# Layer-0 eviction of the first two steps in a raw-semaphore DLRM/CIN kernel whose first two steps run in column halves

A Trainium2 kernel in raw Bass, reviewed for correctness before it was run.

## The reference

~~~python
import numpy as np
import jax
import jax.numpy as jnp
def _softmax(x, axis=-1):
    return jax.nn.softmax(x, axis=axis)
def _gelu(x):
    return jax.nn.gelu(x, approximate=True)
def _silu(x):
    return jax.nn.silu(x)
def _sigmoid(x):
    return jax.nn.sigmoid(x)
def _layernorm(x, axis=-1, eps=1e-05):
    m = jnp.mean(x, axis=axis, keepdims=True)
    v = jnp.var(x, axis=axis, keepdims=True)
    return (x - m) / jnp.sqrt(v + eps)
def _scatter_add(tgt, idx, src, axis=0):
    return tgt.at[idx].add(src)
def _segment_sum(src, seg, n):
    return jax.ops.segment_sum(src, seg, n)
kernel_name = 'mk_dlrm_tower_d1_rec_r8_418a2e'
def setup_inputs(seed: int=0):
    np.random.seed(seed)
    _w = jnp.asarray
    def _rec_inputs():
        import jax
        import jax.numpy as jnp
        _tk = jax.random.key(seed)
        dense_ctx = jax.random.normal(jax.random.fold_in(_tk, 190), (2048, 16), jnp.float32)
        ids = jnp.stack([jax.random.randint(jax.random.fold_in(_tk, 200 + f), (2048,), 0, v, jnp.int32) for f, v in enumerate([1000, 125000, 12500, 1000, 1000, 1250, 125000, 125000, 12500, 1000, 125000, 12500, 1250, 12500, 1250, 125000, 1250, 12500, 1000, 1250, 1000, 1000, 12500, 125000, 12500, 12500, 125000, 1000, 12500, 1250, 1000, 1250])], axis=1)
        tbl_0 = 0.05 * jax.random.normal(jax.random.fold_in(_tk, 500 + 0), (1000, 16), jnp.float32)
        tbl_1 = 0.05 * jax.random.normal(jax.random.fold_in(_tk, 500 + 1), (125000, 16), jnp.float32)
        tbl_2 = 0.05 * jax.random.normal(jax.random.fold_in(_tk, 500 + 2), (12500, 16), jnp.float32)
        tbl_3 = 0.05 * jax.random.normal(jax.random.fold_in(_tk, 500 + 3), (1000, 16), jnp.float32)
        tbl_4 = 0.05 * jax.random.normal(jax.random.fold_in(_tk, 500 + 4), (1000, 16), jnp.float32)
        tbl_5 = 0.05 * jax.random.normal(jax.random.fold_in(_tk, 500 + 5), (1250, 16), jnp.float32)
        tbl_6 = 0.05 * jax.random.normal(jax.random.fold_in(_tk, 500 + 6), (125000, 16), jnp.float32)
        tbl_7 = 0.05 * jax.random.normal(jax.random.fold_in(_tk, 500 + 7), (125000, 16), jnp.float32)
        tbl_8 = 0.05 * jax.random.normal(jax.random.fold_in(_tk, 500 + 8), (12500, 16), jnp.float32)
        tbl_9 = 0.05 * jax.random.normal(jax.random.fold_in(_tk, 500 + 9), (1000, 16), jnp.float32)
        tbl_10 = 0.05 * jax.random.normal(jax.random.fold_in(_tk, 500 + 10), (125000, 16), jnp.float32)
        tbl_11 = 0.05 * jax.random.normal(jax.random.fold_in(_tk, 500 + 11), (12500, 16), jnp.float32)
        tbl_12 = 0.05 * jax.random.normal(jax.random.fold_in(_tk, 500 + 12), (1250, 16), jnp.float32)
        tbl_13 = 0.05 * jax.random.normal(jax.random.fold_in(_tk, 500 + 13), (12500, 16), jnp.float32)
        tbl_14 = 0.05 * jax.random.normal(jax.random.fold_in(_tk, 500 + 14), (1250, 16), jnp.float32)
        tbl_15 = 0.05 * jax.random.normal(jax.random.fold_in(_tk, 500 + 15), (125000, 16), jnp.float32)
        tbl_16 = 0.05 * jax.random.normal(jax.random.fold_in(_tk, 500 + 16), (1250, 16), jnp.float32)
        tbl_17 = 0.05 * jax.random.normal(jax.random.fold_in(_tk, 500 + 17), (12500, 16), jnp.float32)
        tbl_18 = 0.05 * jax.random.normal(jax.random.fold_in(_tk, 500 + 18), (1000, 16), jnp.float32)
        tbl_19 = 0.05 * jax.random.normal(jax.random.fold_in(_tk, 500 + 19), (1250, 16), jnp.float32)
        tbl_20 = 0.05 * jax.random.normal(jax.random.fold_in(_tk, 500 + 20), (1000, 16), jnp.float32)
        tbl_21 = 0.05 * jax.random.normal(jax.random.fold_in(_tk, 500 + 21), (1000, 16), jnp.float32)
        tbl_22 = 0.05 * jax.random.normal(jax.random.fold_in(_tk, 500 + 22), (12500, 16), jnp.float32)
        tbl_23 = 0.05 * jax.random.normal(jax.random.fold_in(_tk, 500 + 23), (125000, 16), jnp.float32)
        tbl_24 = 0.05 * jax.random.normal(jax.random.fold_in(_tk, 500 + 24), (12500, 16), jnp.float32)
        tbl_25 = 0.05 * jax.random.normal(jax.random.fold_in(_tk, 500 + 25), (12500, 16), jnp.float32)
        tbl_26 = 0.05 * jax.random.normal(jax.random.fold_in(_tk, 500 + 26), (125000, 16), jnp.float32)
        tbl_27 = 0.05 * jax.random.normal(jax.random.fold_in(_tk, 500 + 27), (1000, 16), jnp.float32)
        tbl_28 = 0.05 * jax.random.normal(jax.random.fold_in(_tk, 500 + 28), (12500, 16), jnp.float32)
        tbl_29 = 0.05 * jax.random.normal(jax.random.fold_in(_tk, 500 + 29), (1250, 16), jnp.float32)
        tbl_30 = 0.05 * jax.random.normal(jax.random.fold_in(_tk, 500 + 30), (1000, 16), jnp.float32)
        tbl_31 = 0.05 * jax.random.normal(jax.random.fold_in(_tk, 500 + 31), (1250, 16), jnp.float32)
        _rk = jax.random.fold_in(_tk, 7)
        W_top1 = 0.0693375 * jax.random.normal(jax.random.fold_in(_tk, 801), (208, 512), jnp.float32)
        W_top2 = 0.0441942 * jax.random.normal(jax.random.fold_in(_tk, 802), (512, 256), jnp.float32)
        W_top3 = 0.0625 * jax.random.normal(jax.random.fold_in(_tk, 803), (256, 1), jnp.float32)
        b_top1 = jnp.zeros((512,), jnp.float32)
        b_top2 = jnp.zeros((256,), jnp.float32)
        return (dense_ctx, ids, tbl_0, tbl_1, tbl_2, tbl_3, tbl_4, tbl_5, tbl_6, tbl_7, tbl_8, tbl_9, tbl_10, tbl_11, tbl_12, tbl_13, tbl_14, tbl_15, tbl_16, tbl_17, tbl_18, tbl_19, tbl_20, tbl_21, tbl_22, tbl_23, tbl_24, tbl_25, tbl_26, tbl_27, tbl_28, tbl_29, tbl_30, tbl_31, W_top1, b_top1, W_top2, b_top2, W_top3)
    dense_ctx, ids, tbl_0, tbl_1, tbl_2, tbl_3, tbl_4, tbl_5, tbl_6, tbl_7, tbl_8, tbl_9, tbl_10, tbl_11, tbl_12, tbl_13, tbl_14, tbl_15, tbl_16, tbl_17, tbl_18, tbl_19, tbl_20, tbl_21, tbl_22, tbl_23, tbl_24, tbl_25, tbl_26, tbl_27, tbl_28, tbl_29, tbl_30, tbl_31, W_top1, b_top1, W_top2, b_top2, W_top3 = _rec_inputs()
    def _L0_rec_setup():
        import jax, jax.numpy as jnp
        import numpy as np
        B, M, D = (2048, 32, 16)
        LAYERS = [64, 64, 64]
        key = jax.random.key(seed)
        ks = jax.random.split(key, 4)
        inp = {'embeddings': jax.random.normal(ks[0], (B, M, D), dtype=jnp.float32)}
        hk_1 = M
        for i, hk in enumerate(LAYERS):
            scale = (2.0 / (M * hk_1 + hk)) ** 0.5
            inp[f'W{i}'] = jax.random.normal(ks[i + 1], (M, hk_1, hk), dtype=jnp.float32) * scale
            hk_1 = hk
        return inp
    _L0_rec_all = _L0_rec_setup()
    _L0_rec_in = {k: v for k, v in _L0_rec_all.items() if k in ('W0', 'W1', 'W2')}
    del _L0_rec_all
    return {'dense_ctx': dense_ctx, 'ids': ids, 'tbl_0': tbl_0, 'tbl_1': tbl_1, 'tbl_2': tbl_2, 'tbl_3': tbl_3, 'tbl_4': tbl_4, 'tbl_5': tbl_5, 'tbl_6': tbl_6, 'tbl_7': tbl_7, 'tbl_8': tbl_8, 'tbl_9': tbl_9, 'tbl_10': tbl_10, 'tbl_11': tbl_11, 'tbl_12': tbl_12, 'tbl_13': tbl_13, 'tbl_14': tbl_14, 'tbl_15': tbl_15, 'tbl_16': tbl_16, 'tbl_17': tbl_17, 'tbl_18': tbl_18, 'tbl_19': tbl_19, 'tbl_20': tbl_20, 'tbl_21': tbl_21, 'tbl_22': tbl_22, 'tbl_23': tbl_23, 'tbl_24': tbl_24, 'tbl_25': tbl_25, 'tbl_26': tbl_26, 'tbl_27': tbl_27, 'tbl_28': tbl_28, 'tbl_29': tbl_29, 'tbl_30': tbl_30, 'tbl_31': tbl_31, 'W_top1': W_top1, 'b_top1': b_top1, 'W_top2': W_top2, 'b_top2': b_top2, 'W_top3': W_top3, 'L0_rec_W0': _L0_rec_in['W0'], 'L0_rec_W1': _L0_rec_in['W1'], 'L0_rec_W2': _L0_rec_in['W2']}
def reference(dense_ctx, ids, tbl_0, tbl_1, tbl_2, tbl_3, tbl_4, tbl_5, tbl_6, tbl_7, tbl_8, tbl_9, tbl_10, tbl_11, tbl_12, tbl_13, tbl_14, tbl_15, tbl_16, tbl_17, tbl_18, tbl_19, tbl_20, tbl_21, tbl_22, tbl_23, tbl_24, tbl_25, tbl_26, tbl_27, tbl_28, tbl_29, tbl_30, tbl_31, W_top1, b_top1, W_top2, b_top2, W_top3, L0_rec_W0, L0_rec_W1, L0_rec_W2):
    import jax
    import jax.numpy as jnp
    def _L0_rec_ref(embeddings, W0, W1, W2):
        import jax, jax.numpy as jnp
        import numpy as np
        B, M, D = (2048, 32, 16)
        LAYERS = [64, 64, 64]
        x0 = embeddings
        xk = x0
        outs = []
        for W in (W0, W1, W2):
            xk = jax.nn.relu(jnp.einsum('bmd,bhd,mhk->bkd', x0, xk, W))
            outs.append(jnp.sum(xk, axis=2))
        return jnp.concatenate(outs, axis=1)
    e = jnp.stack([tbl_0[ids[:, 0]], tbl_1[ids[:, 1]], tbl_2[ids[:, 2]], tbl_3[ids[:, 3]], tbl_4[ids[:, 4]], tbl_5[ids[:, 5]], tbl_6[ids[:, 6]], tbl_7[ids[:, 7]], tbl_8[ids[:, 8]], tbl_9[ids[:, 9]], tbl_10[ids[:, 10]], tbl_11[ids[:, 11]], tbl_12[ids[:, 12]], tbl_13[ids[:, 13]], tbl_14[ids[:, 14]], tbl_15[ids[:, 15]], tbl_16[ids[:, 16]], tbl_17[ids[:, 17]], tbl_18[ids[:, 18]], tbl_19[ids[:, 19]], tbl_20[ids[:, 20]], tbl_21[ids[:, 21]], tbl_22[ids[:, 22]], tbl_23[ids[:, 23]], tbl_24[ids[:, 24]], tbl_25[ids[:, 25]], tbl_26[ids[:, 26]], tbl_27[ids[:, 27]], tbl_28[ids[:, 28]], tbl_29[ids[:, 29]], tbl_30[ids[:, 30]], tbl_31[ids[:, 31]]], axis=1)
    z = _L0_rec_ref(e, L0_rec_W0, L0_rec_W1, L0_rec_W2)
    z = z.reshape(z.shape[0], -1)
    h = jnp.concatenate([z, dense_ctx], axis=1)
    h = jnp.maximum(h @ W_top1 + b_top1, 0.0)
    h = jnp.maximum(h @ W_top2 + b_top2, 0.0)
    y = h @ W_top3
    return y
_drawn_inputs = setup_inputs
def setup_inputs(seed=0):
    import zlib
    import numpy as np
    out = dict(_drawn_inputs(seed))
    spreads = {'b_top1': (0.0, 2.0), 'b_top2': (0.0, 0.8)}
    factors = {'tbl_0': 8.0,
     'tbl_1': 8.0,
     'tbl_2': 8.0,
     'tbl_3': 8.0,
     'tbl_4': 8.0,
     'tbl_5': 8.0,
     'tbl_6': 8.0,
     'tbl_7': 8.0,
     'tbl_8': 8.0,
     'tbl_9': 8.0,
     'tbl_10': 8.0,
     'tbl_11': 8.0,
     'tbl_12': 8.0,
     'tbl_13': 8.0,
     'tbl_14': 8.0,
     'tbl_15': 8.0,
     'tbl_16': 8.0,
     'tbl_17': 8.0,
     'tbl_18': 8.0,
     'tbl_19': 8.0,
     'tbl_20': 8.0,
     'tbl_21': 8.0,
     'tbl_22': 8.0,
     'tbl_23': 8.0,
     'tbl_24': 8.0,
     'tbl_25': 8.0,
     'tbl_26': 8.0,
     'tbl_27': 8.0,
     'tbl_28': 8.0,
     'tbl_29': 8.0,
     'tbl_30': 8.0,
     'tbl_31': 8.0,
     'L0_rec_W0': 3.591,
     'L0_rec_W1': 8.0,
     'L0_rec_W2': 8.0,
     'dense_ctx': 7.664}
    for name, (base, spread) in spreads.items():
        noise = np.random.default_rng([zlib.crc32(name.encode()), seed]).standard_normal(out[name].shape)
        drawn = base * np.exp(spread * noise) if base else spread * noise
        out[name] = jnp.asarray(drawn.astype(out[name].dtype))
    for name, factor in factors.items():
        out[name] = (out[name] * factor).astype(out[name].dtype)
    return out
~~~

## The kernel before

This version failed with a data race:

~~~text
PsumBankConflict: PSUM bank conflict (core 0): PE WRITE(acc0) and the earlier Activation READ(acc0) both use PSUM bank 0, partitions 0-31, and nothing orders them: the earlier instruction is Activation instruction #17 and engine PE is only synchronized with Activation instructions through #15. Two engines may not access one 2048-byte PSUM bank within the same 32-partition quadrant at the same time, reads included and whether or not their bytes overlap (here partitions 0-63 on Activation and 0-63 on PE): the bank is one single-ported RAM per partition and the hardware does not arbitrate. On trn2 the NEFF runs to completion and NRT reports TRAINIUM_NC_ERROR_TYPE_PSUM_COLLISION (NRT_EXEC_COMPLETED_WITH_ERR, code 1004), a colliding read can return corrupted data and a colliding Activation or DVE write is mostly dropped; measured for every pairing of a PE write, an Activation read or write and a DVE read or write in one block, clean across quadrants and across banks. Order the two with a semaphore wait, or put them on different banks. (neuron-cc's scheduler fences such pairs, in a pass concourse does not run; Tile serializes the accesses to each PSUM bank.)
Prior Instruction I-2732 : ACT Activation out=[dt.float32@xa_set+65536:[[1024, 64], [1, 256]]] in=[dt.float32@acc0_set:[[512, 64], [1, 256]], 0, 1, 0] func=ActivationFunctionType.Relu 
[cut]
~~~

~~~python
from contextlib import ExitStack
import concourse.bass as bass
from concourse import mybir
import numpy as np
ALU = mybir.AluOpType
ACT = mybir.ActivationFunctionType
AX_X = mybir.AxisListType.X
F32 = mybir.dt.float32
I32 = mybir.dt.int32
P = 128
FIELDS = 32
DIM = 16
K = 64
BATCH = 2048
Q = P // FIELDS
SB = 64
STEPS = BATCH // SB
COLS = SB * DIM
BLK = COLS // 2
XI = COLS // Q // DIM
TILES = BATCH // P
C0 = 5
CP = C0 - 1
CL = FIELDS * K // P
NT = CL // 2
NA = CP
POOL_CHUNK = NT - 1
CD = CL - 1
RING = 10
SP_QUADS, ACT_QUADS = (0, 1), (2, 3)
ALL_QUADS = 0, 2, 1, 3
H1, H2 = 512, 256
DENSE = 16
TOP = K + DENSE
GROUPS_L1 = [(0, 3), (3, 2), (5, 2), (8, 3), (11, 3), (14, 2)]
GROUPS_L2 = [(0, 2), (2, 3), (5, 2), (8, 3), (11, 1), (12, 2), (14, 2)]
GROUPS_LAST = [(0, 2), (2, 3), (5, 2), (8, 3), (11, 1), (12, 2), (14, 1), (15, 1)]
A_USED = CD - (NT - NA)
POOL_AFTER_L1, POOL_AFTER_L2 = 9, 11
POOL_AFTER_L1_OF_0, POOL_AFTER_L2_OF_0 = 4, 14
L0_AFTER = 3
L0_OF_1_AFTER = 10, 13
L0_OF_2_AFTER = 7
GATHERED_BEFORE, THEN = 44, 4
MLP1_AFTER, MLP2_AFTER, MLP3_AFTER = 5, 5, 13
BUSY_BETWEEN, BUSY_BEHIND = 2, 4
BUSY_AT_END = 2, 1
LATE_MLP1_AFTER, LATE_MLP2_AFTER, LATE_MLP3_AFTER = 4, 15, 6
def gathers_before(s):
    return min(GATHERED_BEFORE + XI * s, XI * STEPS)
def sums_by_act(s):
    return s % 2 == 1 and s >= 5
def stored(s):
    return 32 * (s + 3)
def l0_by_dve(s):
    return min(2 * CP * (s + 1), 5 * CP)
def l0_by_pool(s):
    return CP * (s - 1) - CP // 2
def of_block(x, b):
    return x.rearrange("p (h b n) -> p b h n", h=2, b=2)[:, b]
def halves(acc):
    return acc.rearrange("p (h n) -> p h n", h=2)
def dve_slot(c):
    return c if c < POOL_CHUNK else c - 1
def dve_from(s, layer):
    if layer == 1:
        return max(0, 2 * CD * s - CD)
    return min(2 * CD * (s + 1), 2 * CD * STEPS - CD)
def pool_from(s, layer):
    if layer == 1:
        return max(0, 2 * s - 1)
    return min(2 * s + 2, 2 * STEPS - 1)
def build_kernel(nc, ids, table, first_row, dense_t, w0_mh, w0_hm, w1, w2, w_top1, b_top1, w_top2,
                 b_top2, w_top3, scratch, y):
    with ExitStack() as ctx:
        def sb(name, shape, dt=F32):
            return ctx.enter_context(nc.sbuf_tensor(name, shape, dt))
        def psum(name, shape, dt=F32):
            return ctx.enter_context(nc.psum_tensor(name, shape, dt))
        def sem(name):
            return ctx.enter_context(nc.semaphore(name))
        ids_s = sb("ids_s", [P, STEPS * XI], I32)
        first_s = sb("first_s", [P, 1], I32)
        x_rows = sb("x_rows", [P, 2, XI * DIM])
        spread = sb("spread", [P, 3, NT, COLS])
        q_tile = sb("q_tile", [P, COLS])
        p_dve = sb("p_dve", [P, RING, COLS])
        p_pool = sb("p_pool", [P, COLS])
        x_s = sb("x_s", [P, 2, COLS])
        p_l0 = sb("p_l0", [P, C0, COLS])
        out_l = sb("out_l", [P, 3, BLK])
        z = sb("z", [P, 2, 3, 2, SB // 2])
        z_all = sb("z_all", [P, 2, P])
        h1 = sb("h1", [P, H1 // P, P])
        h2 = sb("h2", [P, H2 // P, P])
        y_row = sb("y_row", [1, P])
        w0_b = sb("w0_b", [P, CP, K])
        w0_s = sb("w0_s", [P, C0, K])
        w1_s = sb("w1_s", [P, CL, K])
        w2_s = sb("w2_s", [P, CL, K])
        wt1 = sb("wt1", [P, 2, H1])
        wt2 = sb("wt2", [P, H1 // P, H2])
        wt3 = sb("wt3", [P, H2 // P])
        bt1 = sb("bt1", [P, H1 // P])
        bt2 = sb("bt2", [P, H2 // P])
        acc0 = psum("acc0", [P, BLK])
        acc1 = [psum(f"acc1_{u}", [P, BLK]) for u in range(2)]
        acc2 = psum("acc2", [P, BLK])
        xa = psum("xa", [P, COLS])
        xb = psum("xb", [P, COLS])
        ids_loaded = sem("ids_loaded")
        ids_rest_loaded = sem("ids_rest_loaded")
        w_loaded = sem("w_loaded")
        ids_ready = sem("ids_ready")
        w0_ready = sem("w0_ready")
        gathered = [sem(f"gathered{u}") for u in range(2)]
        x_stored = sem("x_stored")
        q_loaded = sem("q_loaded")
        half_gathered = [[sem(f"half{b}_of_step{s}_gathered") for b in range(2)] for s in range(2)]
        half_q_loaded = [[sem(f"half{b}_of_step{s}_q_loaded") for b in range(2)] for s in range(2)]
        half_a_loaded = [[sem(f"half{b}_of_step{s}_a_loaded") for b in range(2)] for s in range(2)]
        a_loaded = [sem(f"a_loaded{u}") for u in range(3)]
        b_loaded = [sem(f"b_loaded{u}") for u in range(3)]
        l0_made = sem("l0_made")
        l0_made_by_dve = sem("l0_made_by_dve")
        squares_made = sem("squares_made")
        l0_used = sem("l0_used")
        dve_made = sem("dve_made")
        dve_used = sem("dve_used")
        pool_made = sem("pool_made")
        pool_used = sem("pool_used")
        x1s_ready = sem("x1s_ready")
        x2s_ready = sem("x2s_ready")
        x1a_ready = sem("x1a_ready")
        x1b_ready = sem("x1b_ready")
        x2a_ready = sem("x2a_ready")
        x2b_ready = sem("x2b_ready")
        out_ready = [sem(f"out{n}_ready") for n in range(3)]
        z_made = [sem(f"z{n}_made") for n in range(3)]
        z_moved = sem("z_moved")
        dense_loaded = sem("dense_loaded")
        mlp_made = sem("mlp_made")
        mlp_done = sem("mlp_done")
        y_stored = sem("y_stored")
        CONSTS = [
            (w0_s[:, 0:CP, :], w0_mh[0:CP * P].rearrange("(c p) k -> p c k", p=P)),
            (w0_b[:], w0_hm.rearrange("(c p) k -> p c k", p=P)),
            (w0_s[0:FIELDS, CP, :], w0_mh[CP * P:]),
            (w1_s[:], w1.rearrange("(c p) k -> p c k", p=P)),
            (w2_s[:], w2.rearrange("(c p) k -> p c k", p=P)),
            (wt2[:], w_top2.rearrange("(c p) n -> p c n", p=P)),
            (wt3[:], w_top3), (bt1[:], b_top1), (bt2[:], b_top2),
            (wt1[:, 0, :], w_top1[0:P]), (wt1[0:TOP, 1, :], w_top1[P:]),
        ]
        LOADED = 16 * len(CONSTS)
        FIRST_IDS = 2 * XI
        block = ctx.enter_context(nc.Block())
        def store_half_by(engine, s, b):
            engine.wait_ge(half_gathered[s][b], 16 * XI // 2)
            n = XI // 2 * DIM
            for first in 0, FIELDS:
                dst = scratch[s, first:first + FIELDS, b * BLK:(b + 1) * BLK].rearrange(
                    "m (j n) -> m j n", j=Q)
                engine.dma_start(dst, x_rows[:, s, b * n:(b + 1) * n]).then_inc(x_stored, 16)
        def load_tiles_by(engine, s, first_tile, n, quads, signal):
            for q in quads:
                o = Q * first_tile + q + 1
                first = scratch[s, o:o + 1, :]
                src = bass.AP(first.tensor, first.offset, [[COLS, FIELDS], [Q * COLS, n], [1, COLS]])
                engine.dma_start(spread[q * FIELDS:(q + 1) * FIELDS, s % 3, first_tile:first_tile + n, :],
                                 src).then_inc(signal, 16)
        def load_half_by(engine, s, b, quads):
            cols = slice(b * BLK, (b + 1) * BLK)
            for q in quads:
                engine.dma_start(q_tile[q * FIELDS:(q + 1) * FIELDS, cols],
                                 scratch[s, 0:FIELDS, cols]).then_inc(half_q_loaded[s][b], 16)
            for i, n, signal in ((0, NA, half_a_loaded[s][0]),) if b == 0 else \
                    ((0, NA // 2, half_a_loaded[s][1]), (NA // 2, NA - NA // 2, a_loaded[s])):
                for q in quads:
                    o = Q * i + q + 1
                    first = scratch[s, o:o + 1, cols]
                    src = bass.AP(first.tensor, first.offset, [[COLS, FIELDS], [Q * COLS, n], [1, BLK]])
                    engine.dma_start(spread[q * FIELDS:(q + 1) * FIELDS, s, i:i + n, cols],
                                     src).then_inc(signal, 16)
        @block.sync
        def _(sp):
            def store_x(s):
                sp.wait_ge(gathered[s % 2], 16 * XI * (s // 2))
                for first in 0, FIELDS:
                    dst = scratch[s, first:first + FIELDS, :].rearrange("m (j n) -> (m j) n", j=Q)
                    sp.dma_start(dst, x_rows[:, s % 2, :]).then_inc(x_stored, 16)
            def load_half(s, b, quads):
                load_half_by(sp, s, b, quads)
            def load_a(s):
                if s >= 3:
                    sp.wait_ge(dve_made, dve_from(s - 3, 2) + A_USED)
                sp.wait_ge(x_stored, stored(s))
                load_tiles_by(sp, s, 0, NA, ALL_QUADS, a_loaded[s % 3])
            def load_b(s, quads):
                if s >= 3:
                    sp.wait_ge(dve_made, dve_from(s - 3, 2) + CD)
                    sp.wait_ge(pool_made, pool_from(s - 3, 2) + 1)
                load_tiles_by(sp, s, NA, NT - NA, quads, b_loaded[s % 3])
            def q_is_free(s):
                if s >= 1:
                    sp.wait_ge(l0_made_by_dve, l0_by_dve(s - 1))
                    sp.wait_ge(squares_made, 2 * s)
                if s >= 3:
                    sp.wait_ge(l0_made, l0_by_pool(s - 1))
            def load_q(s):
                q_is_free(s)
                for q in ALL_QUADS:
                    sp.dma_start(q_tile[q * FIELDS:(q + 1) * FIELDS, :],
                                 scratch[s, 0:FIELDS, :]).then_inc(q_loaded, 16)
            sp.dma_start(ids_s[:, 0:FIRST_IDS], ids[:, 0:FIRST_IDS]).then_inc(ids_loaded, 16)
            sp.dma_start(first_s[:], first_row).then_inc(ids_loaded, 16)
            sp.dma_start(ids_s[:, FIRST_IDS:], ids[:, FIRST_IDS:]).then_inc(ids_rest_loaded, 16)
            for dst, src in CONSTS:
                sp.dma_start(dst, src).then_inc(w_loaded, 16)
            for b in range(2):
                store_half_by(sp, 0, b)
                sp.wait_ge(x_stored, 32 * (b + 1))
                load_half(0, b, SP_QUADS)
            load_b(0, SP_QUADS)
            store_half_by(sp, 1, 0)
            sp.wait_ge(x_stored, 96)
            q_is_free(1)
            load_half(1, 0, ALL_QUADS)
            sp.wait_ge(x_stored, 128)
            load_half(1, 1, SP_QUADS)
            load_b(1, SP_QUADS)
            store_x(2)
            sp.wait_ge(x_stored, stored(2))
            load_q(2)
            load_a(2)
            for s in range(2, STEPS):
                load_b(s, ALL_QUADS)
                if s + 1 < STEPS:
                    store_x(s + 1)
                    load_a(s + 1)
                    load_q(s + 1)
        @block.gpsimd
        def _(pool):
            def gather(n):
                s, i = divmod(n, XI)
                if n == 0:
                    pool.wait_ge(ids_ready, 1)
                if n == FIRST_IDS:
                    pool.wait_ge(ids_ready, 2)
                if i == 0 and s >= 2:
                    pool.wait_ge(x_stored, stored(s - 2) if s >= 4 else 64 * (s - 1))
                nc.gpsimd.indirect_dma_start(
                    out=x_rows[:, s % 2, i * DIM:(i + 1) * DIM], out_offset=None, in_=table,
                    in_offset=bass.IndirectOffsetOnAxis(ap=ids_s[:, n:n + 1], axis=0),
                ).then_inc(half_gathered[s][i * 2 // XI] if s < 2 else gathered[s % 2], 16)
            def first_layer_products(s):
                pool.wait_ge(q_loaded, 16 * Q * (s - 1))
                pool.wait_ge(a_loaded[s % 3], 16 * Q * (s // 3 + 1))
                pool.wait_ge(l0_used, 2 * s)
                q = q_tile[:].rearrange("p (o n) -> p o n", o=1).broadcast_to([P, 2, COLS])
                for c in (0, 2) if s > 2 else (2,):
                    nc.gpsimd.tensor_tensor(p_l0[:, c:c + 2, :], spread[:, s % 3, c:c + 2, :],
                                            q, ALU.mult).then_inc(l0_made, 2)
            def product(s, layer):
                n = pool_from(s, layer)
                pool.wait_ge(x1s_ready if layer == 1 else x2s_ready, s + 1)
                if layer == 1:
                    pool.wait_ge(b_loaded[s % 3], 16 * Q * (s // 3 + 1))
                if n > 0:
                    pool.wait_ge(pool_used, n)
                nc.gpsimd.tensor_tensor(p_pool[:], spread[:, s % 3, POOL_CHUNK, :], x_s[:, layer - 1, :],
                                        ALU.mult).then_inc(pool_made, 1)
            def gathers(first, end):
                for n in range(min(first, XI * STEPS), min(end, XI * STEPS)):
                    gather(n)
            gathers(0, 3 * XI)
            product(0, 1)
            gathers(3 * XI, 3 * XI + THEN)
            product(1, 1)
            gathers(3 * XI + THEN, gathers_before(1))
            for s in range(1, STEPS):
                n = gathers_before(s)
                if s + 1 < STEPS:
                    first_layer_products(s + 1)
                if s > 1:
                    gathers(n, n + THEN)
                product(s - 1, 2)
                gathers(n + THEN if s > 1 else n, n + 2 * THEN if s > 1 else n + THEN)
                if s + 1 < STEPS:
                    product(s + 1, 1)
                gathers(n + 2 * THEN if s > 1 else n + THEN, n + XI)
            product(STEPS - 1, 2)
        @block.scalar
        def _(act):
            def relu_a(acc, signal):
                for b in range(2):
                    for to in 0, K:
                        last = nc.scalar.activation(of_block(xa[to:to + K, :], b),
                                                    halves(acc[b * K:(b + 1) * K, :]), ACT.Relu)
                last.then_inc(signal, 1)
            def half_relu_a(acc, h):
                for b in range(2):
                    for to in 0, K:
                        last = nc.scalar.activation(of_block(xa[to:to + K, :], b)[:, h],
                                                    halves(acc[b * K:(b + 1) * K, :])[:, h], ACT.Relu)
                return last
            def relu_b(acc, signal):
                for b in range(2):
                    lo, hi = acc[b * K:b * K + FIELDS, :], acc[b * K + FIELDS:(b + 1) * K, :]
                    for q in range(Q):
                        last = nc.scalar.activation(of_block(xb[q * FIELDS:(q + 1) * FIELDS, :], b),
                                                    halves(hi if q % 2 == 0 else lo), ACT.Relu)
                last.then_inc(signal, 1)
            def relu_s(acc, layer, signal):
                for b in range(2):
                    for to in 0, K:
                        last = nc.scalar.activation(of_block(x_s[to:to + K, layer - 1, :], b),
                                                    halves(acc[b * K:(b + 1) * K, :]), ACT.Relu)
                last.then_inc(signal, 1)
            def squares(s):
                act.wait_ge(q_loaded, 16 * Q * (s - 1))
                act.wait_ge(l0_used, 2 * s)
                nc.scalar.activation(p_l0[0:FIELDS, CP, :], q_tile[0:FIELDS, :],
                                     ACT.Square).then_inc(squares_made, 2)
            def half_squares(s, b):
                act.wait_ge(half_q_loaded[s][b], 16 * Q)
                if s > 0:
                    act.wait_ge(l0_used, 2 * s)
                cols = slice(b * BLK, (b + 1) * BLK)
                nc.scalar.activation(p_l0[0:FIELDS, CP, cols], q_tile[0:FIELDS, cols],
                                     ACT.Square).then_inc(squares_made, 1)
            def x1_a(s):
                if s == 1:
                    act.wait_ge(dve_made, POOL_CHUNK)
                if s >= 2:
                    act.wait_ge(dve_made, dve_from(s - 2, 2) + POOL_CHUNK)
                if s < 2:
                    for h in range(2):
                        act.wait_ge(l0_used, 2 * s + h + 1)
                        last = half_relu_a(acc0, h)
                    last.then_inc(x1a_ready, 1)
                else:
                    act.wait_ge(l0_used, 2 * (s + 1))
                    relu_a(acc0, x1a_ready)
            def x1_s(s):
                if s > 0:
                    act.wait_ge(pool_made, pool_from(s - 1, 1) + 1)
                relu_s(acc0, 1, x1s_ready)
            def out_0(s):
                if s > 0:
                    act.wait_ge(z_made[0], s)
                nc.scalar.activation(out_l[:, 0, :], acc0[:], ACT.Relu).then_inc(out_ready[0], 1)
            def sums_0(s, part):
                act.wait_ge(out_ready[0], s + 1)
                for i in range(part * SB // 4, (part + 1) * SB // 4):
                    cols = out_l[:, 0, i * DIM:(i + 1) * DIM]
                    last = nc.scalar.activation(cols, cols, ACT.Relu,
                                                accum_out=z[:, s // 2 % 2, 0, 1, i:i + 1])
                if part == 1:
                    last.then_inc(z_made[0], 1)
            def x1_b(s):
                if s == 1:
                    act.wait_ge(dve_made, CD)
                if s >= 2:
                    act.wait_ge(dve_made, dve_from(s - 2, 2) + CD)
                relu_b(acc0, x1b_ready)
            def x2_a(s):
                act.wait_ge(dve_used, dve_from(s, 1) + CD)
                if s == 0:
                    act.wait_ge(pool_used, 1)
                if s + 1 < STEPS:
                    act.wait_ge(dve_made, dve_from(s + 1, 1) + POOL_CHUNK)
                else:
                    act.wait_ge(dve_made, dve_from(s - 1, 2) + POOL_CHUNK)
                relu_a(acc1[s % 2], x2a_ready)
            def x2_b(s):
                if s + 1 < STEPS:
                    act.wait_ge(dve_made, dve_from(s + 1, 1) + CD)
                else:
                    act.wait_ge(dve_made, dve_from(s - 1, 2) + CD)
                relu_b(acc1[s % 2], x2b_ready)
            def x2_s(s):
                if s > 0:
                    act.wait_ge(pool_made, pool_from(s - 1, 2) + 1)
                relu_s(acc1[s % 2], 2, x2s_ready)
            def out_1(s):
                if s > 0:
                    act.wait_ge(z_made[1], s)
                nc.scalar.activation(out_l[:, 1, :], acc1[s % 2][:], ACT.Relu).then_inc(out_ready[1], 1)
            def out_2(s):
                act.wait_ge(dve_used, dve_from(s, 2) + CD)
                if s > 0:
                    act.wait_ge(z_made[2], s)
                nc.scalar.activation(out_l[:, 2, :], acc2[:], ACT.Relu).then_inc(out_ready[2], 1)
            def move_sums(t, to, k, n):
                to_cols = z_all[to:to + K, k, :].rearrange("p (u h b i) -> p b u h i", u=2, h=2, b=2)
                for b in range(2):
                    last = nc.scalar.activation(
                        to_cols[:, b], z[b * K:(b + 1) * K, t % 2, n].rearrange("p u (h i) -> p u h i", h=2),
                        ACT.Copy)
                return last
            def move_z01(t):
                act.wait_ge(z_made[0], 2 * (t + 1))
                move_sums(t, 0, 0, 0)
                act.wait_ge(z_made[1], 2 * (t + 1))
                move_sums(t, K, 0, 1)
            def move_z2(t):
                act.wait_ge(z_made[2], 2 * (t + 1))
                move_sums(t, 0, 1, 2).then_inc(z_moved, 1)
            def load_dense(t):
                act.dma_start(z_all[K:TOP, 1, :], dense_t[:, t * P:(t + 1) * P]).then_inc(dense_loaded, 16)
            def mlp1(t):
                act.wait_ge(mlp_made, 3 * t + 1)
                for n in range(H1 // P):
                    last = nc.scalar.activation(h1[:, n, :], acc0[:, n * P:(n + 1) * P], ACT.Relu,
                                                bias=bt1[:, n:n + 1])
                last.then_inc(mlp_done, 1)
                if t + 1 < TILES:
                    load_dense(t + 1)
            def mlp2(t):
                act.wait_ge(mlp_made, 3 * t + 2)
                for n in range(H2 // P):
                    last = nc.scalar.activation(h2[:, n, :], acc0[:, n * P:(n + 1) * P], ACT.Relu,
                                                bias=bt2[:, n:n + 1])
                last.then_inc(mlp_done, 1)
            def mlp3(t):
                act.wait_ge(mlp_made, 3 * t + 3)
                if t > 0:
                    act.wait_ge(y_stored, 16 * t)
                nc.scalar.activation(y_row[:], acc0[0:1, 0:P], ACT.Copy).then_inc(mlp_done, 1)
                act.wait_ge(mlp_done, 3 * t + 3)
                act.dma_start(y[:, t * P:(t + 1) * P], y_row[:]).then_inc(y_stored, 16)
            load_dense(0)
            for b in range(2):
                act.wait_ge(x_stored, 32 * (b + 1))
                load_half_by(act, 0, b, ACT_QUADS)
                if b == 1:
                    load_tiles_by(act, 0, NA, NT - NA, ACT_QUADS, b_loaded[0])
                half_squares(0, b)
            act.wait_ge(w_loaded, LOADED)
            x1_a(0)
            x1_s(0)
            out_0(0)
            for s in range(STEPS):
                t = s // 2 - 2
                even = s % 2 == 0
                x1_b(s)
                if s >= 2:
                    out_2(s - 2)
                if s >= 1:
                    x2_a(s - 1)
                if sums_by_act(s):
                    sums_0(s, 0)
                if s == 0:
                    store_half_by(act, 1, 1)
                    half_squares(1, 0)
                    act.wait_ge(x_stored, 128)
                    load_half_by(act, 1, 1, ACT_QUADS)
                    load_tiles_by(act, 1, NA, NT - NA, ACT_QUADS, b_loaded[1])
                    half_squares(1, 1)
                if s > 1 and s + 1 < STEPS:
                    squares(s + 1)
                if t >= 0 and even:
                    mlp1(t)
                if t >= 0 and not even:
                    mlp2(t)
                if sums_by_act(s):
                    sums_0(s, 1)
                if s == STEPS - 1:
                    move_z01(TILES - 2)
                    move_z2(TILES - 2)
                if s >= 1:
                    x2_b(s - 1)
                if s == 1:
                    squares(2)
                if t >= 0 and not even:
                    mlp3(t)
                if s >= 1:
                    x2_s(s - 1)
                    out_1(s - 1)
                if s % 2 == 1 and 3 <= s < STEPS - 1:
                    move_z01(s // 2 - 1)
                    move_z2(s // 2 - 1)
                if s + 1 < STEPS:
                    x1_a(s + 1)
                    x1_s(s + 1)
                    out_0(s + 1)
            x2_a(STEPS - 1)
            mlp1(TILES - 2)
            out_2(STEPS - 2)
            x2_b(STEPS - 1)
            mlp2(TILES - 2)
            x2_s(STEPS - 1)
            out_1(STEPS - 1)
            mlp3(TILES - 2)
            move_z01(TILES - 1)
            out_2(STEPS - 1)
            move_z2(TILES - 1)
            mlp1(TILES - 1)
            mlp2(TILES - 1)
            mlp3(TILES - 1)
            act.wait_ge(y_stored, 16 * TILES)
        @block.vector
        def _(dve):
            def over(x, n):
                return x.rearrange("p (o n) -> p o n", o=1).broadcast_to([P, n, x.shape[1]])
            def products(s, layer, c, n):
                i = dve_from(s, layer) + dve_slot(c)
                if i + n > RING:
                    dve.wait_ge(dve_used, i + n - RING)
                to, tile = i % RING, c % NT
                x = xa if c < NT else xb
                nc.vector.tensor_tensor(p_dve[:, to:to + n, :], spread[:, s % 3, tile:tile + n, :],
                                        over(x[:], n), ALU.mult).then_inc(dve_made, n)
            def layer1(s, c, n):
                if c == 0:
                    dve.wait_ge(x1a_ready, s + 1)
                    dve.wait_ge(a_loaded[s % 3], 16 * Q * (s // 3 + 1))
                if c <= NA < c + n:
                    dve.wait_ge(b_loaded[s % 3], 16 * Q * (s // 3 + 1))
                if c == NT:
                    dve.wait_ge(x1b_ready, s + 1)
                products(s, 1, c, n)
            def layer2(s, c, n):
                if c == 0:
                    dve.wait_ge(x2a_ready, s + 1)
                if c == NT:
                    dve.wait_ge(x2b_ready, s + 1)
                products(s, 2, c, n)
            def sums(s, n):
                if s % 2 == 0 and s >= 4:
                    dve.wait_ge(z_moved, s // 2 - 1)
                dve.wait_ge(out_ready[n], s + 1)
                nc.vector.reduce_sum(z[:, s // 2 % 2, n, s % 2, :],
                                     out_l[:, n, :].rearrange("p (i d) -> p i d", d=DIM),
                                     AX_X).then_inc(z_made[n], 1)
            def first_layer_half(s, b, first, n):
                dve.wait_ge(half_q_loaded[s][b], 16 * Q)
                if b == 0:
                    dve.wait_ge(half_a_loaded[s][0], 16 * Q)
                elif first == 0:
                    dve.wait_ge(half_a_loaded[s][1], 16 * Q)
                else:
                    dve.wait_ge(a_loaded[s], 16 * Q)
                if s > 0:
                    dve.wait_ge(l0_used, 2 * s)
                cols = slice(b * BLK, (b + 1) * BLK)
                nc.vector.tensor_tensor(p_l0[:, first:first + n, cols], spread[:, s, first:first + n, cols],
                                        over(q_tile[:, cols], n), ALU.mult).then_inc(l0_made_by_dve, n)
            def first_layer_of_2():
                dve.wait_ge(q_loaded, 16 * Q)
                dve.wait_ge(a_loaded[2], 16 * Q)
                dve.wait_ge(l0_used, 4)
                n = CP // 2
                nc.vector.tensor_tensor(p_l0[:, 0:n, :], spread[:, 2, 0:n, :],
                                        over(q_tile[:], n), ALU.mult).then_inc(l0_made_by_dve, 2 * n)
            dve.wait_ge(ids_loaded, 32)
            nc.vector.tensor_tensor(ids_s[:, 0:FIRST_IDS], ids_s[:, 0:FIRST_IDS],
                                    first_s[:].broadcast_to([P, FIRST_IDS]), ALU.add).then_inc(ids_ready, 1)
            dve.wait_ge(ids_rest_loaded, 16)
            nc.vector.tensor_tensor(ids_s[:, FIRST_IDS:], ids_s[:, FIRST_IDS:],
                                    first_s[:].broadcast_to([P, STEPS * XI - FIRST_IDS]),
                                    ALU.add).then_inc(ids_ready, 1)
            dve.wait_ge(w_loaded, LOADED)
            for part in (w0_s[:, 0:CP - 1, :], w0_b[:, 0:CP - 1, :]), \
                    (w0_s[0:K, CP - 1, :], w0_b[0:K, CP - 1, :]), \
                    (w0_s[K:P - FIELDS, CP - 1, :], w0_b[K:P - FIELDS, CP - 1, :]):
                nc.vector.tensor_tensor(part[0], part[0], part[1], ALU.add).then_inc(w0_ready, 1)
            first_layer_half(0, 0, 0, CP)
            first_layer_half(0, 1, 0, CP // 2)
            first_layer_half(0, 1, CP // 2, CP // 2)
            for s in range(STEPS):
                for c, n in GROUPS_L1:
                    if c == NT:
                        if not sums_by_act(s):
                            sums(s, 0)
                        if s >= 2:
                            sums(s - 2, 1)
                    if s == 0 and c == L0_OF_1_AFTER[0] + 1:
                        first_layer_half(1, 0, 0, CP)
                    if s == 0 and c == L0_OF_1_AFTER[1] + 1:
                        first_layer_half(1, 1, 0, CP // 2)
                        first_layer_half(1, 1, CP // 2, CP // 2)
                    layer1(s, c, n)
                if s >= 2:
                    sums(s - 2, 2)
                if s >= 1:
                    for c, n in GROUPS_L2:
                        if s == 1 and c == L0_OF_2_AFTER + 1:
                            first_layer_of_2()
                        layer2(s - 1, c, n)
            for c, n in GROUPS_LAST:
                if c == NT:
                    sums(STEPS - 2, 1)
                    sums(STEPS - 2, 2)
                if c == CL - 2:
                    sums(STEPS - 1, 1)
                layer2(STEPS - 1, c, n)
            sums(STEPS - 1, 2)
        @block.tensor
        def _(pe):
            def contract(acc, w, prod, start, stop):
                for b in range(2):
                    last = nc.tensor.matmul(halves(acc[b * K:(b + 1) * K, :]), w, of_block(prod, b),
                                            start=start, stop=stop)
                return last
            def layer0(s, mlp_evictions):
                if mlp_evictions > 0:
                    pe.wait_ge(mlp_done, mlp_evictions)
                pe.wait_ge(x1b_ready, s)
                pe.wait_ge(out_ready[0], s)
                for c in CP, *range(CP):
                    rows = P if c < CP else FIELDS
                    if c == CP:
                        pe.wait_ge(squares_made, 2 * (s + 1))
                    elif s == 2 and c < CP // 2:
                        pe.wait_ge(l0_made_by_dve, l0_by_dve(2))
                    else:
                        pe.wait_ge(l0_made, l0_by_pool(s) - CP + c + 1)
                    last = contract(acc0, w0_s[0:rows, c, :], p_l0[0:rows, c, :], c == CP, c == CP - 1)
                last.then_inc(l0_used, 2)
            def layer0_half(s, h):
                if s > 0 and h == 0:
                    pe.wait_ge(x1b_ready, s)
                    pe.wait_ge(out_ready[0], s)
                for c in CP, *range(CP):
                    rows = P if c < CP else FIELDS
                    if c == CP:
                        pe.wait_ge(squares_made, 2 * s + h + 1)
                    else:
                        pe.wait_ge(l0_made_by_dve, 2 * CP * s + CP * h + c + 1)
                    for b in range(2):
                        last = nc.tensor.matmul(halves(acc0[b * K:(b + 1) * K, :])[:, h], w0_s[0:rows, c, :],
                                                of_block(p_l0[0:rows, c, :], b)[:, h],
                                                start=c == CP, stop=c == CP - 1)
                last.then_inc(l0_used, 1)
            def keep_busy(acc, n):
                for _ in range(n):
                    nc.tensor.matmul(acc[0:K, :], w1_s[:, 0, :],
                                     wt2[:, 0:BLK // H2, :].rearrange("p k n -> p (k n)"), start=True, stop=True)
            def pool_chunk(s, stop):
                pe.wait_ge(pool_made, pool_from(s, 1) + 1)
                contract(acc1[s % 2], w1_s[:, POOL_CHUNK, :], p_pool[:], False, stop
                         ).then_inc(pool_used, 1)
            def layer1(s, c):
                if c == 0 and s >= 2:
                    pe.wait_ge(out_ready[1], s - 1)
                if c != POOL_CHUNK:
                    i = dve_from(s, 1) + dve_slot(c)
                    pe.wait_ge(dve_made, i + 1)
                    contract(acc1[s % 2], w1_s[:, c, :], p_dve[:, i % RING, :], c == 0,
                             c == CL - 1 and s > 0).then_inc(dve_used, 1)
                if s == 1 and c == POOL_AFTER_L1_OF_0:
                    pool_chunk(0, True)
                if s > 0 and c == POOL_AFTER_L1:
                    pool_chunk(s, False)
            def layer2(s, c):
                if c == 0 and s > 0:
                    pe.wait_ge(out_ready[2], s)
                if c != POOL_CHUNK:
                    i = dve_from(s, 2) + dve_slot(c)
                    pe.wait_ge(dve_made, i + 1)
                    contract(acc2, w2_s[:, c, :], p_dve[:, i % RING, :], c == 0, c == CL - 1
                             ).then_inc(dve_used, 1)
                if c == (POOL_AFTER_L2 if s > 0 else POOL_AFTER_L2_OF_0):
                    pe.wait_ge(pool_made, pool_from(s, 2) + 1)
                    contract(acc2, w2_s[:, POOL_CHUNK, :], p_pool[:], False, False
                             ).then_inc(pool_used, 1)
            def mlp1(t):
                pe.wait_ge(z_moved, t + 1)
                pe.wait_ge(dense_loaded, 16 * (t + 1))
                pe.wait_ge(x1b_ready, min(2 * t + 5, STEPS))
                pe.wait_ge(out_ready[0], min(2 * t + 5, STEPS))
                if t > 0:
                    pe.wait_ge(mlp_done, 3 * t)
                for n in range(H1 // P):
                    cols = slice(n * P, (n + 1) * P)
                    nc.tensor.matmul(acc0[:, cols], wt1[:, 0, cols], z_all[:, 0, :],
                                     start=True, stop=False)
                    last = nc.tensor.matmul(acc0[:, cols], wt1[0:TOP, 1, cols], z_all[0:TOP, 1, :],
                                            start=False, stop=True)
                last.then_inc(mlp_made, 1)
            def mlp2(t):
                pe.wait_ge(mlp_done, 3 * t + 1)
                pe.wait_ge(x1b_ready, min(2 * t + 6, STEPS))
                pe.wait_ge(out_ready[0], min(2 * t + 6, STEPS))
                for n in range(H2 // P):
                    cols = slice(n * P, (n + 1) * P)
                    for k in range(H1 // P):
                        last = nc.tensor.matmul(acc0[:, cols], wt2[:, k, cols], h1[:, k, :],
                                                start=(k == 0), stop=(k == H1 // P - 1))
                last.then_inc(mlp_made, 1)
            def mlp3(t):
                pe.wait_ge(mlp_done, 3 * t + 2)
                for k in range(H2 // P):
                    last = nc.tensor.matmul(acc0[0:1, 0:P], wt3[:, k:k + 1], h2[:, k, :],
                                            start=(k == 0), stop=(k == H2 // P - 1))
                last.then_inc(mlp_made, 1)
            pe.wait_ge(w_loaded, LOADED)
            pe.wait_ge(w0_ready, 3)
            layer0_half(0, 0)
            keep_busy(acc2, BUSY_BETWEEN)
            layer0_half(0, 1)
            keep_busy(acc2, BUSY_BEHIND)
            for s in range(STEPS):
                t = s // 2 - 2
                even = s % 2 == 0
                for c in range(CL):
                    layer1(s, c)
                    if t >= 0 and even and c == MLP1_AFTER:
                        mlp1(t)
                    if t >= 0 and not even and c == MLP2_AFTER:
                        mlp2(t)
                    if t >= 0 and not even and c == MLP3_AFTER:
                        mlp3(t)
                    if s == 0 and c in L0_OF_1_AFTER:
                        layer0_half(1, L0_OF_1_AFTER.index(c))
                if s > 0:
                    for c in range(CL):
                        layer2(s - 1, c)
                        if c == (L0_AFTER if s > 1 else L0_OF_2_AFTER) and s + 1 < STEPS:
                            layer0(s + 1, 3 * t + (1 if even else 3))
                        if s + 1 == STEPS and c == LATE_MLP1_AFTER:
                            mlp1(TILES - 2)
                        if s + 1 == STEPS and c == LATE_MLP2_AFTER:
                            mlp2(TILES - 2)
            for c in range(CL):
                layer2(STEPS - 1, c)
                if c == LATE_MLP3_AFTER:
                    mlp3(TILES - 2)
            pe.wait_ge(out_ready[1], STEPS)
            keep_busy(acc1[0], BUSY_AT_END[0])
            mlp1(TILES - 1)
            keep_busy(acc1[0], BUSY_AT_END[1])
            mlp2(TILES - 1)
            mlp3(TILES - 1)
def pairs():
    delta, m = np.divmod(np.arange(CP * P), FIELDS)
    m = np.concatenate([m, np.arange(FIELDS)])
    return m, (m + np.concatenate([delta + 1, np.zeros(FIELDS, int)])) % FIELDS
def layer_rows():
    c, p = np.divmod(np.arange(CL * P), P)
    m = (p % FIELDS + Q * (c % NT) + p // FIELDS + 1) % FIELDS
    h = (p + FIELDS * (c // NT)) % K
    return m * K + h
def kernel(**inputs):
    import concourse.bacc as bacc
    from concourse.bass_utils import run_bass_kernel_spmd
    raw = {k: np.asarray(v) for k, v in inputs.items()}
    m, h = pairs()
    w0 = raw["L0_rec_W0"]
    tables = [raw[f"tbl_{f}"] for f in range(FIELDS)]
    starts = np.cumsum([0] + [len(t) for t in tables[:-1]]).astype(np.int32)
    ids = raw["ids"].reshape(STEPS, Q, XI, FIELDS).transpose(3, 1, 0, 2).reshape(P, STEPS, XI)
    ids_of_halves = raw["ids"][:2 * SB].reshape(2, 2, Q, XI // 2, FIELDS).transpose(4, 2, 0, 1, 3)
    arrays = dict(
        ids=np.concatenate([ids_of_halves.reshape(P, 2, XI), ids[:, 2:]], axis=1).reshape(P, STEPS * XI),
        table=np.concatenate(tables), first_row=np.repeat(starts, Q)[:, None],
        dense_t=raw["dense_ctx"].T, w0_mh=w0[m, h], w0_hm=w0[h, m][:CP * P],
        w1=raw["L0_rec_W1"].reshape(FIELDS * K, K)[layer_rows()],
        w2=raw["L0_rec_W2"].reshape(FIELDS * K, K)[layer_rows()],
        w_top1=raw["W_top1"], b_top1=raw["b_top1"].reshape(H1 // P, P).T,
        w_top2=raw["W_top2"], b_top2=raw["b_top2"].reshape(H2 // P, P).T,
        w_top3=raw["W_top3"].reshape(H2 // P, P).T,
    )
    arrays = {f"in_{k}": np.ascontiguousarray(v) for k, v in arrays.items()}
    nc = bacc.Bacc("TRN2", target_bir_lowering=False, num_devices=1)
    aps = {k[3:]: nc.dram_tensor(k, v.shape, mybir.dt.from_np(v.dtype), kind="ExternalInput").ap()
           for k, v in arrays.items()}
    y = nc.dram_tensor("y", (1, BATCH), F32, kind="ExternalOutput").ap()
    scratch = nc.dram_tensor("x0_of_steps", (STEPS, 2 * FIELDS, COLS), F32, kind="Internal").ap()
    build_kernel(nc, scratch=scratch, y=y, **aps)
    result = run_bass_kernel_spmd(nc, [arrays], core_ids=[0])
    return result.results[0]["y"].reshape(BATCH, 1)
~~~

## The change

The first two steps of the pipeline are gathered, stored, loaded and multiplied in column halves, so that TensorE can start layer 0 early. ScalarE used to apply the ReLU to `acc0` half by half, while TensorE was still filling the other half of the same PSUM bank. This version lets `x1_a` wait for both halves through `l0_used` and then evict the whole accumulator with `relu_a`, the same for every step. `half_relu_a` is no longer needed and is removed.

~~~diff
--- before.py
+++ after.py
@@ -297,14 +297,8 @@
                     for to in 0, K:
                         last = nc.scalar.activation(of_block(xa[to:to + K, :], b),
                                                     halves(acc[b * K:(b + 1) * K, :]), ACT.Relu)
                 last.then_inc(signal, 1)
-            def half_relu_a(acc, h):
-                for b in range(2):
-                    for to in 0, K:
-                        last = nc.scalar.activation(of_block(xa[to:to + K, :], b)[:, h],
-                                                    halves(acc[b * K:(b + 1) * K, :])[:, h], ACT.Relu)
-                return last
             def relu_b(acc, signal):
                 for b in range(2):
                     lo, hi = acc[b * K:b * K + FIELDS, :], acc[b * K + FIELDS:(b + 1) * K, :]
                     for q in range(Q):
@@ -333,16 +327,10 @@
                 if s == 1:
                     act.wait_ge(dve_made, POOL_CHUNK)
                 if s >= 2:
                     act.wait_ge(dve_made, dve_from(s - 2, 2) + POOL_CHUNK)
-                if s < 2:
-                    for h in range(2):
-                        act.wait_ge(l0_used, 2 * s + h + 1)
-                        last = half_relu_a(acc0, h)
-                    last.then_inc(x1a_ready, 1)
-                else:
-                    act.wait_ge(l0_used, 2 * (s + 1))
-                    relu_a(acc0, x1a_ready)
+                act.wait_ge(l0_used, 2 * (s + 1))
+                relu_a(acc0, x1a_ready)
             def x1_s(s):
                 if s > 0:
                     act.wait_ge(pool_made, pool_from(s - 1, 1) + 1)
                 relu_s(acc0, 1, x1s_ready)
~~~

## The check

The check is the build for the chip, then a run in the instruction-level simulator with its race detector on. The run must end, and the outputs must be finite and agree with the reference within bounds. The ways it can end:

A. it passes
B. a data race: two accesses to the same memory (SBUF, PSUM or DRAM) that nothing orders, a PSUM bank conflict among them
C. a semaphore race: a wait that different increments can meet, or an increment or clear that is not ordered with a wait and can change what the wait sees
D. deadlock or hang: instructions wait on each other for ever, whether the build finds the cycle, the simulator stops, or the run times out
E. NaN or inf turns up in an output or on the way
F. wrong values: finite, but they differ from the reference by more than the check allows
G. a read of memory that was never written or still holds another tile's data, or an access out of bounds
H. the build refuses the kernel: no space, an operand or instruction that the hardware rules do not allow, or a check of the builder such as low-precision accumulation
I. the chip stops the program with an error

## The review, before the run

**The reported conflict.** `layer0_half(s, 0)` and `layer0_half(s, 1)` each add 1 to `l0_used`, and `layer0` adds 2. `act.wait_ge(l0_used, 2 * (s + 1))` therefore waits for 2 at step 0 and 4 at step 1, after both halves. In the other direction, `layer0_half(1, 0)` waits for `x1b_ready` and `out_ready[0]` at 1. Those follow every ScalarE read of step 0's `acc0`. ScalarE reads `acc0` nowhere between the two halves of step 1. Closed.

**Half-1 start flag.** It clears the written bits of the whole bank. By the Trainium skill's PSUM page only bits are cleared, and half 0's group is already finished, so its data stays.

**New deadlock?** `x1_a(0)` needs `half_squares(0, 1)` and ScalarE's own loads, all earlier in its program, and DVE products that do not need ScalarE's later work. `x1_a(1)` needs DVE halves issued before chunks 11 and 14. Those need `l0_used` at 2, SP's loads and, for half 1, ScalarE's own store and loads, which stand earlier in its program. No cycle.

**Other PSUM banks.**
- The eight banks are exactly used: `acc0`, two `acc1`, `acc2`, two for `xa`, two for `xb`.
- `acc1` is rewritten after `out_ready[1] >= s - 1`, and `acc2` after `out_ready[2] >= s`.
- `xa` and `xb` are rewritten after `dve_made` passes the last reader. `x1_a(1)` waits for 7, the seven `xa` products of step 0.
- MLP use of `acc0` is fenced by `x1b_ready`, `out_ready[0]` and `mlp_done`.

**Counts.**
- `squares_made` is 4 after two steps and 6 for step 2.
- `l0_made_by_dve` is 8, 16, then 20, equal to `l0_by_dve(2)`.
- `l0_made` is 2 for step 2, and 4 then 6 for step 3.
- Ring slots never wrap inside a group. `dve_from` gives 0, 15, 30, 45, and 945 for the last layer 2.

**Reuse of SBUF.** `q_tile` half 1 is reloaded by ScalarE only after `l0_used >= 2`, which follows the DVE reads. `p_l0` rewrites also wait on `l0_used`. `x_rows` is regathered after 64 and 128 on `x_stored`.

**Layouts and numerics.** Column halves match `of_block` and `ids_of_halves`. The symmetric pairs leave delta 16 unsummed, as they should. Everything is fp32. SBUF use is about 206 KiB and unchanged.

**Least trusted: `x_stored` in step 1.** Up to 64, SP is the only storer and waits for each half before the next. Then SP runs `store_half_by(sp, 1, 0)` and `sp.wait_ge(x_stored, 96)`, while ScalarE runs `store_half_by(act, 1, 1)` on the same semaphore. Each adds 16 twice.

ScalarE reaches its store after `x1_b(0)`, having waited for `x_stored` 64, `w_loaded`, `l0_used` 2 and `half_gathered[1][1]`. The `l0_used` chain goes back only to SP's loads of step 0, which precede `store_half_by(sp, 1, 0)`. The gathers of step 1 wait on no store. So nothing orders the two pairs of increments.

Any two of the four can lift 64 to 96. If ScalarE's pair lands first, SP runs `load_half(1, 0, ALL_QUADS)` on rows of `scratch[1]` that were never stored.

In likely timing SP's store lands first, so values would come out right, but a happens-before check does not accept that. The earlier run stopped at Activation instruction #17, in step 0's ReLU, before ScalarE reached this store. That run says nothing about it.

The waits on 128 need all four increments and are sound. The other semaphores shared by two engines are either waited on only at their full total (`half_q_loaded`, `half_a_loaded`, `a_loaded`, `b_loaded`) or chained (`z_made[0]` through `out_ready[0]`). `act.wait_ge(x_stored, 96)` before ScalarE's store, or a separate semaphore, would close the gap.

The doubt that remains is whether the detector reports an increment that arrives after the wait has already passed.

Chances: A 42%, B 5%, C 47%, D 2%, E 0.5%, F 1.5%, G 1%, H 0.5%, I 0.5%.

Forecast: C

## The result

The version failed with a semaphore race.

~~~text
SemaphoreRace: Activation (I-2749) increments semaphore 107:x_stored from 96 to 112 and is not ordered after SP (I-91)'s wait for it >= 96, which can be met by SP (I-87) (incremented it to 80), SP (I-88) (incremented it to 96) and also by SP (I-88) (incremented it to 96) and this update: on hardware the wait may pass after either.
~~~

## The repair

A later version passed the same check. Against the failing version:

~~~diff
--- before.py
+++ after.py
@@ -51,7 +51,7 @@
 def sums_by_act(s):
     return s % 2 == 1 and s >= 5
 def stored(s):
-    return 32 * (s + 3)
+    return 32 * (s + 2)
 def l0_by_dve(s):
     return min(2 * CP * (s + 1), 5 * CP)
 def l0_by_pool(s):
@@ -115,6 +115,7 @@
         w0_ready = sem("w0_ready")
         gathered = [sem(f"gathered{u}") for u in range(2)]
         x_stored = sem("x_stored")
+        half_stored_by_act = sem("half_stored_by_act")
         q_loaded = sem("q_loaded")
         half_gathered = [[sem(f"half{b}_of_step{s}_gathered") for b in range(2)] for s in range(2)]
         half_q_loaded = [[sem(f"half{b}_of_step{s}_q_loaded") for b in range(2)] for s in range(2)]
@@ -155,13 +156,13 @@
         LOADED = 16 * len(CONSTS)
         FIRST_IDS = 2 * XI
         block = ctx.enter_context(nc.Block())
-        def store_half_by(engine, s, b):
+        def store_half_by(engine, s, b, signal):
             engine.wait_ge(half_gathered[s][b], 16 * XI // 2)
             n = XI // 2 * DIM
             for first in 0, FIELDS:
                 dst = scratch[s, first:first + FIELDS, b * BLK:(b + 1) * BLK].rearrange(
                     "m (j n) -> m j n", j=Q)
-                engine.dma_start(dst, x_rows[:, s, b * n:(b + 1) * n]).then_inc(x_stored, 16)
+                engine.dma_start(dst, x_rows[:, s, b * n:(b + 1) * n]).then_inc(signal, 16)
         def load_tiles_by(engine, s, first_tile, n, quads, signal):
             for q in quads:
                 o = Q * first_tile + q + 1
@@ -218,15 +219,15 @@
             for dst, src in CONSTS:
                 sp.dma_start(dst, src).then_inc(w_loaded, 16)
             for b in range(2):
-                store_half_by(sp, 0, b)
+                store_half_by(sp, 0, b, x_stored)
                 sp.wait_ge(x_stored, 32 * (b + 1))
                 load_half(0, b, SP_QUADS)
             load_b(0, SP_QUADS)
-            store_half_by(sp, 1, 0)
+            store_half_by(sp, 1, 0, x_stored)
             sp.wait_ge(x_stored, 96)
             q_is_free(1)
             load_half(1, 0, ALL_QUADS)
-            sp.wait_ge(x_stored, 128)
+            sp.wait_ge(half_stored_by_act, 32)
             load_half(1, 1, SP_QUADS)
             load_b(1, SP_QUADS)
             store_x(2)
@@ -248,7 +249,9 @@
                 if n == FIRST_IDS:
                     pool.wait_ge(ids_ready, 2)
                 if i == 0 and s >= 2:
-                    pool.wait_ge(x_stored, stored(s - 2) if s >= 4 else 64 * (s - 1))
+                    pool.wait_ge(x_stored, stored(s - 2))
+                if i == 0 and s == 3:
+                    pool.wait_ge(half_stored_by_act, 32)
                 nc.gpsimd.indirect_dma_start(
                     out=x_rows[:, s % 2, i * DIM:(i + 1) * DIM], out_offset=None, in_=table,
                     in_offset=bass.IndirectOffsetOnAxis(ap=ids_s[:, n:n + 1], axis=0),
@@ -440,9 +443,9 @@
                 if sums_by_act(s):
                     sums_0(s, 0)
                 if s == 0:
-                    store_half_by(act, 1, 1)
+                    store_half_by(act, 1, 1, half_stored_by_act)
                     half_squares(1, 0)
-                    act.wait_ge(x_stored, 128)
+                    act.wait_ge(half_stored_by_act, 32)
                     load_half_by(act, 1, 1, ACT_QUADS)
                     load_tiles_by(act, 1, NA, NT - NA, ACT_QUADS, b_loaded[1])
                     half_squares(1, 1)
~~~

## Which parts matter

Each of these was run through the same check:

- only the part of the repair at lines 54 to 54 (from `return 32 * (s + 3)`) of the failing version: failed with a semaphore race, as before
- the repair without its part at lines 54 to 54 (from `return 32 * (s + 3)`) of the failing version: deadlocked ("DeadlockException: Deadlock detected! / simulate(): machine quiescent with 40 timeline(s) still parked — deadlock: /   core 0 I-114: parked on SemWait { wait: SyncWait { sync_type: semaphore, id: 107, ant_name: Some("x_stored"), wait_mode: sem_ge_imm, wait_value: Some(160), wait_reg: None }, receive_overhead_ns: 0 }")
- the repair without its part at lines 164 to 164 (from `engine.dma_start(dst, x_rows[:, s, b * n:(b + 1) * n]).then_inc(x_stor`) of the failing version: failed with a semaphore race, as before
- the repair without its part at lines 229 to 229 (from `sp.wait_ge(x_stored, 128)`) of the failing version: deadlocked ("DeadlockException: Deadlock detected! / simulate(): machine quiescent with 40 timeline(s) still parked — deadlock: /   core 0 I-101: parked on SemWait { wait: SyncWait { sync_type: semaphore, id: 107, ant_name: Some("x_stored"), wait_mode: sem_ge_imm, wait_value: Some(128), wait_reg: None }, receive_overhead_ns: 0 }")

## Why

The fault is one semaphore, `x_stored`, raised by two engines whose stores nothing orders, with a wait below the joint total.

`store_half_by` ends in `.then_inc(x_stored, 16)` and issues two stores, so each call adds 32. SP calls it for both halves of step 0 and waits on `32 * (b + 1)` after each, so the count is exactly 64 when SP goes on. Then SP runs `store_half_by(sp, 1, 0)` and `sp.wait_ge(x_stored, 96)`. ScalarE, in its trip `s == 0`, runs `store_half_by(act, 1, 1)` on the same semaphore.

Before that store ScalarE has waited for `x_stored` at 64, for `w_loaded`, for `l0_used` at 2 and for `half_gathered[1][1]`. None of these depends on SP's store of step 1. So four increments of 16 are loose above 64, and any two of them reach 96.

The message names one such pair. SP's I-87 and I-88 took the count to 80 and 96 in this run. I-88 together with ScalarE's I-2749 would also give 96, with I-87 still outstanding. The run itself had the safe order, since I-2749 lifted the count from 96 to 112. The checker objects to the other order being possible. In that order `load_half(1, 0, ALL_QUADS)` can read `scratch[1]` before its first half is fully stored.

The change under review did not create this. The same store and wait stood in the earlier version, whose run stopped at the `acc0` bank conflict in `x1_a(0)`, ahead of this store in ScalarE's program. The repair keeps `relu_a` for every step and passes, so that conflict is gone.

The curing line of the repair is `.then_inc(signal, 16)`, with ScalarE passing `half_stored_by_act`. Without the change to the increment line the race came back. With it, 96 can be met only by SP's own six stores. That is a cure, not a silencing: the wait now means that the half is stored.

The rest keeps the counts and orderings consistent, because `x_stored` is now 32 lower from step 1 on:

- `stored(s)` becomes `32 * (s + 2)`. Alone it left the race. Left out, a wait for 160 never ended. SP issues `store_x(2)`, which brings the count to 128, then stands at `sp.wait_ge(x_stored, stored(2))`. The next stores, `store_x(3)`, come later in SP's own code.
- SP's wait before `load_half(1, 1, SP_QUADS)` moves to `half_stored_by_act`. Left out, a wait for 128 never ended. The count is 96 there, and `store_x(2)` stands behind the wait in SP's code.
- The gather of step 3 gets a second wait, since `stored(1)` no longer covers ScalarE's store, which reads `x_rows`. ScalarE's own wait moves too. Neither was left out in a run.

ScalarE's later load of whole rows of step 1 also reads half 0. After the repair this is ordered through `half_squares(1, 0)`, which waits for SP's loads made behind the wait for 96.

The deadlock messages name no engine. That the parked instruction is SP's is read from the code and from its number lying close to I-91. Whether an `act.wait_ge(x_stored, 96)` before ScalarE's store would also pass is not settled (not run).

## On a chip

Yes, if ScalarE's store lands early enough: SP could then load rows of `scratch[1]` that are not yet stored, and the kernel would compute from whatever those rows held, though in the simulated timing SP's store landed first. This rests on the code and on the Trainium skill's page "DMA: Bandwidth & Descriptors", which says that DMAs in flight on one semaphore can fill each other's count, that this was seen to give stale reads, and that nothing orders DMAs across the 16 DMA engines.

## The review in hindsight

The review was right in letter and place. The step that decided it was tracing what ScalarE had waited for before its store: "The `l0_used` chain goes back only to SP's loads of step 0, which precede `store_half_by(sp, 1, 0)`." From that, "Any two of the four can lift 64 to 96" covers the pair that the tool's message names. It also did not take the earlier run as evidence for lines that run never reached.

Its open doubt, whether an increment after the threshold would be reported, was answered by the run: the increment reported went from 96 to 112. That doubt had kept a pass nearly level with the race.

One real gap is in the suggested cure. "or a separate semaphore, would close the gap" leaves out that the waits for 128 and `stored(s)` count ScalarE's 32 as well. The runs show that leaving either `stored(s)` or SP's wait for 128 unchanged deadlocks.

## What to carry to other kernels

When two engines raise one semaphore, list for every wait the increments that could be outstanding at that moment. If a subset that can land without one of the intended increments, because nothing orders them, reaches the threshold, it is a race even when the timing comes out right. Giving one engine's stores their own semaphore cured it here, but each threshold on the old semaphore that counted the moved increments must drop by that amount or be replaced by a wait on the new semaphore, or the program can wait for a count that never comes, and each wait that relied on the moved stores must be checked for a wait on the new semaphore, or that ordering is lost. After a fix for an early failure, review the code behind that point afresh, since the failing run never reached it.
